# A change to a kernel

A Trainium2 kernel in Tile. Each change is traced through the code before it is run; then its result is given, and at the end why.

## The inputs

From the reference program:

~~~python
kernel_name = 'mk_seq_postln_d4_jaxref_r8_78e143'
~~~

The reference program's inputs, by name, type and shape:

~~~text
L0_attn_x: float32 [1, 1024, 256]
L0_attn_Wq: float32 [256, 2048]
L0_attn_Wk: float32 [256, 512]
L0_attn_Wv: float32 [256, 512]
L0_attn_Wo: float32 [2048, 256]
L0_attn_lam: float32 [16]
L0_ffn_Wr: float32 [256, 8]
L0_ffn_Wg: float32 [8, 256, 256]
L0_ffn_Wu: float32 [8, 256, 256]
L0_ffn_Wd: float32 [8, 256, 256]
L1_attn_Wq: float32 [256, 2048]
L1_attn_bq: float32 [2048]
L1_attn_Wk: float32 [256, 2048]
L1_attn_bk: float32 [2048]
L1_attn_Wv: float32 [256, 2048]
L1_attn_bv: float32 [2048]
L1_attn_Wo: float32 [2048, 256]
L1_attn_bo: float32 [256]
L1_ffn_w_gate_up: float32 [2048, 256]
L1_ffn_w_proj: float32 [256, 1024]
L2_attn_W_qkv: float32 [768, 256]
L2_attn_W_proj: float32 [256, 256]
L2_ffn_gate_W_packed: int32 [2048, 128]
L2_ffn_gate_scales: float32 [2048, 8]
L2_ffn_up_W_packed: int32 [2048, 128]
L2_ffn_up_scales: float32 [2048, 8]
L2_ffn_down_W_packed: int32 [256, 1024]
L2_ffn_down_scales: float32 [256, 64]
L3_attn_Wq: float32 [2048, 256]
L3_attn_Wk: float32 [512, 256]
L3_attn_Wv: float32 [512, 256]
L3_attn_Wo: float32 [256, 2048]
L3_attn_q_scale: float32 [128]
L3_attn_k_scale: float32 [128]
L3_ffn_router_w: float32 [64, 256]
L3_ffn_gate_up_proj: float32 [64, 128, 256]
L3_ffn_down_proj: float32 [64, 256, 64]
L3_ffn_shared_gate_w: float32 [64, 256]
L3_ffn_shared_up_w: float32 [64, 256]
L3_ffn_shared_down_w: float32 [256, 64]
L3_ffn_shared_expert_gate_w: float32 [1, 256]
~~~

## The kernel

This version passes the check below. Parts that the changes do not touch are left out, as marked.

~~~python
import math
from contextlib import ExitStack, contextmanager
import ml_dtypes
import numpy as np
import concourse.bass as bass
import concourse.tile as tile
from concourse import mybir
from concourse._compat import with_exitstack
from concourse.masks import make_causal_mask, make_identity
F32 = mybir.dt.float32
BF16 = mybir.dt.bfloat16
I32 = mybir.dt.int32
# ... lines 13 to 16 left out
P = 128
T = 1024
NT = T // P
D = 256
NC = D // P
HALF = 512
PAD = 64
NEG = -1e30
LN_EPS = 1e-5
class Kit:
    def __init__(self, ctx, tc):
        self.tc, self.nc = tc, tc.nc
        self.count = 0
        sizes = {
            "const": 1, "state": 1, "w": 10, "st": 16,
        }
        self.pools = {
            n: ctx.enter_context(tc.tile_pool(name=n, bufs=b)) for n, b in sizes.items()
        }
        self.constants()
    @contextmanager
    def scope(self, wide=2, **sizes):
        sizes = sizes or dict(q=5, k=5, v=12, pt=3, p4=4, ot=6, t2=8)
        with ExitStack() as ctx:
            for n, b in sizes.items():
                self.pools[n] = ctx.enter_context(
                    self.tc.tile_pool(name=f"{n}_{self.count}", bufs=b, reuse_waits="tile")
# ... lines 44 to 52 left out
    def tile(self, pool, shape, dtype=F32, tag=None, bufs=None):
        self.count += 1
        tag = tag or pool
        return self.pools[pool].tile(
            list(shape), dtype, tag=tag, name=f"{tag}_{self.count}", bufs=bufs
        )
    def wide(self):
        return self.tile("wide", [P, 2 * HALF])
    def bank(self):
        return self.tile("bank", [P, HALF])
    def weights(self, shape, source):
        t = self.tile("w", shape)
        self.nc.sync.dma_start(out=t, in_=source)
        return t
    def constants(self):
        nc = self.nc
        def const(tag, shape, dtype=F32):
            return self.tile("const", shape, dtype, tag)
        self.ident = const("ident", [P, P])
# ... lines 72 to 76 left out
        for h in range(2):
            rows = slice(h * 64, h * 64 + 64)
            nc.gpsimd.memset(mask, 0.0)
            for first in range(2):
                sides = ((h * 64 - 1, 1, -1), (PAD - h * 64, -1, 1))
                for base, step, mult in ((-PAD, 1, 0),) if first else sides:
# ... lines 83 to 86 left out
                for b in range(2):
                    if first == 0:
                        nc.gpsimd.tensor_copy(self.near[rows, b], mask[rows])
                    if first == 0 or b == 0:
                        nc.gpsimd.tensor_copy(self.near_first[rows, b], mask[rows])
        self.same = const("same", [P, P], BF16)
        for h in (0, 64):
            rows = slice(h, h + 64)
            nc.gpsimd.tensor_copy(
                self.same[rows].rearrange("p (a n) -> p a n", a=2),
                self.ident[rows, rows].unsqueeze(1).to_broadcast([64, 2, 64]),
            )
        self.ones = const("ones", [P, 1])
        nc.gpsimd.memset(self.ones, 1.0)
        self.blocks = const("blocks", [P, P], BF16)
        nc.gpsimd.memset(self.blocks, 0.0)
        for h in (0, 64):
            nc.gpsimd.memset(self.blocks[h : h + 64, h : h + 64], 1.0)
        iota = const("iota_i", [P, 8], I32)
        nc.gpsimd.iota(iota, pattern=[[1, 8]], base=0, channel_multiplier=0)
        self.iota8 = const("iota", [P, 8])
        nc.gpsimd.tensor_copy(self.iota8, iota)
        self.eps = {}
        for e in (LN_EPS, float(np.finfo(np.float32).eps), 1e-6, 128e-6):
            self.eps[e] = const(f"eps{len(self.eps)}", [P, 1])
            nc.gpsimd.memset(self.eps[e], e)
# ... lines 113 to 118 stand in the diff
        for c in range(NC):
            self.nc.tensor.matmul(
                out, lhsT=weight(c), rhs=self.xcols(c, lo, n), start=c == 0, stop=c == NC - 1
            )
    def project_rows(self, out, weight, lo, n=P):
        for c in range(NC):
            self.nc.tensor.matmul(
                out, lhsT=self.xcols(c, lo, n), rhs=weight(c), start=c == 0, stop=c == NC - 1
            )
    def transpose_x(self, split=False):
        for t in range(0, NT, 2):
            ps = self.bank()
            for c in range(NC):
                for i in range(2):
                    at = (c * 2 + i) * P
                    cols = slice(c, D, 2) if split else slice(c * P, (c + 1) * P)
                    self.nc.tensor.transpose(
                        ps[:, at : at + P], self.x[:, t + i, cols], self.ident
                    )
            self.nc.vector.tensor_copy(
                self.xT[:, :, PAD + t * P : PAD + (t + 2) * P],
                ps.rearrange("p (c n) -> p c n", c=NC),
            )
    def layernorm(self):
        nc = self.nc
        stats = self.tile("st", [P, NT, 2])
        for t in range(NT):
            six = self.tile("st", [P, 6])
            nc.vector.bn_stats(six, self.x[:, t, :])
            nc.vector.bn_aggr(stats[:, t, :], six)
        rstd = self.rsqrt(stats[:, :, 1], NT, LN_EPS)
        for t in range(NT):
            nc.vector.tensor_scalar(
# ... lines 152 to 171 stand in the diff
            top = low
        probs = self.tile("p4", [P, 2 * HALF])
        nc.scalar.activation(
# ... lines 175 to 183 stand in the diff
            ps = self.bank()
            for i in range(n):
                self.nc.tensor.transpose(
                    ps[:, i * P : (i + 1) * P],
                    probs[:, (lo + i) * P : (lo + i + 1) * P], self.ident,
                )
            self.nc.scalar.copy(
                pts[lo // 4][:, :n, slot * P : (slot + 1) * P],
                ps[:, : n * P].rearrange("p (b q) -> p b q", b=n),
            )
    def scores(self, query, key, n):
        s = self.wide()
        for lo in range(0, n, HALF):
            m = min(HALF, n - lo)
            self.nc.tensor.matmul(
# ... lines 199 to 218 stand in the diff
        for i, (size, gate, up, down, more) in enumerate(chunks):
            for half in range(2):
                g, u = self.bank()[:size], self.bank()[:size]
                self.project(g, gate, half * HALF, HALF)
                self.project(u, up, half * HALF, HALF)
                h = hidden(g, u, half, more)
                for m in range(NC):
                    nc.tensor.matmul(
                        acc[m][:, half * HALF : (half + 1) * HALF],
                        lhsT=down[:, m * P : (m + 1) * P], rhs=h,
                        start=i == 0, stop=i == count - 1,
                    )
        return acc
    def add_ffn(self, acc, scale=None):
        nc = self.nc
        yT = []
        for m in range(NC):
            y = self.tile("p4", [P, T])
            for half in range(2):
                cols = slice(half * HALF, (half + 1) * HALF)
                (nc.scalar.copy if half else nc.vector.tensor_copy)(y[:, cols], acc[m][:, cols])
            yT.append(y)
        for t in range(NT):
            ps = self.bank()[:, :D]
            for m in range(NC):
                nc.tensor.transpose(
                    ps[:, m * P : (m + 1) * P], yT[m][:, t * P : (t + 1) * P], self.ident
                )
            if scale is None:
                self.add_rows(t, ps)
            else:
                nc.vector.scalar_tensor_tensor(
                    self.x[:, t, :], ps, scale[:, t : t + 1], self.x[:, t, :],
                    ALU.mult, ALU.add,
                )
    def transpose_comb(self, parts, n):
        combT = self.tile("w", [3 * n, T], BF16)
        for half in range(2):
            ps = self.bank()[: 3 * n]
            for i in range(4):
                self.nc.tensor.transpose(
                    ps[:, i * P : (i + 1) * P],
                    parts[:, half * 4 + i].rearrange("p s e -> p (s e)"), self.ident,
# ... lines 262 to 264 left out
    def split3(self, parts, x, shape):
        nc = self.nc
        short = self.tile("st", shape, BF16, tag="short", bufs=2)
        for i in range(2):
            nc.vector.tensor_copy(short, x)
            nc.vector.tensor_copy(parts[i], short)
            nc.vector.tensor_tensor(parts[2], x, short, ALU.subtract)
            x = parts[2]
    def selector(self, n):
        t = self.tile("st", [3 * n, n], BF16, tag=f"select{n}", bufs=1)
        for i in range(3):
            cols = self.ident[: 3 * n, i * n : (i + 1) * n]
            if i == 0:
                self.nc.gpsimd.tensor_copy(t, cols)
# ... lines 279 to 284 stand in the diff
    wk, wq, wo = [None] * 2, [None] * 4, [None] * 4
    def load_keys(i):
        wk[i] = k.weights(
            [P, NC, 512],
            a["L0_attn_Wk"][:, i * 512 : (i + 1) * 512].rearrange("(c p) f -> p c f", p=P),
        )
    def load(g):
        cols = slice(g * 512, (g + 1) * 512)
        wq[g] = k.weights(
            [P, NC, 512], a["L0_attn_Wq"][:, cols].rearrange("(c p) f -> p c f", p=P)
        )
        wo[g] = k.weights(
            [P, 4, D], a["L0_attn_Wo"][cols, :].rearrange("(h p) m -> p h m", p=P)
        )
# ... lines 299 to 301 left out
    load(0)
    wv = k.weights([P, NC, 512], a["L0_attn_Wv"].rearrange("(c p) f -> p c f", p=P))
    lam = k.tile("rope", [P, 4, 2], tag="lam", bufs=1)
    for pair in range(2):
        nc.sync.dma_start(
            out=lam[pair * 64 : pair * 64 + 64],
            in_=a["L0_attn_lam"].rearrange("(g p r) -> g p r", g=4, p=2)[:, pair, :]
            .unsqueeze(0).to_broadcast([64, 4, 2]),
# ... lines 310 to 312 left out
    load(1)
    def rotated(weight, half, first, second, scale):
        parts = []
        for i in range(2):
            ps = k.bank()
            k.project(ps, lambda c: weight(i, c), half * HALF, HALF)
# ... lines 319 to 332 left out
    keys, queries = {}, {}
    def operands(g, half):
        if half == 0:
            keys[g] = [k.tile("k", [P, PAD + T]) for _ in range(2)]
            for kt in keys[g]:
                nc.gpsimd.memset(kt[:, :PAD], 0.0)
        cols = slice(PAD + half * HALF, PAD + (half + 1) * HALF)
# ... lines 340 to 343 left out
        queries[g, half] = [k.tile("q", [P, 8, 2, 64]) for _ in range(2)]
# ... lines 345 to 350 left out
    def make_values(t):
        vt = k.tile("v", [P, 512])
        ps = k.bank()
        k.project_rows(ps, lambda c: wv[:, c, :], t * P)
        nc.scalar.copy(vt, ps)
        odd.append(vt)
        vt = k.tile("v", [P, 512])
        if t == 0:
            nc.gpsimd.memset(vt[:64], 0.0)
        else:
            nc.sync.dma_start(out=vt[:64], in_=odd[t - 1][64:])
        nc.sync.dma_start(out=vt[64:], in_=odd[t][:64])
        even.append(vt)
    runs = [(g, half) for g in range(4) for half in range(2)]
    for _ in operands(*runs[0]):
        pass
    diffs = {}
    units = [(g, t) for g in range(4) for t in range(NT)]
    ahead = iter(())
    for i in range(len(units) + 2):
        if i < len(units):
            g, t = units[i]
            if t % 4 == 0:
                for _ in ahead:
                    pass
                at = i // 4 + 1
# ... lines 377 to 387 left out
def attn0_probs(k, t, g, queries, keys, lam):
    nc = k.nc
    sc = k.wide()
    for r in range(2):
        rows = slice(r * 64, r * 64 + 64)
# ... lines 393 to 398 left out
    sc = sc.rearrange("p (r f b n) -> p r f b n", r=2, f=2, b=2)
    for f in range(2):
        for b in range(2):
            for r in range(2):
                rows = slice(r * 64, r * 64 + 64)
# ... lines 404 to 409 left out
    st = k.tile("st", [P, 5, 8])
    top, total = st[:, 0, :], st[:, 1, :]
# ... lines 412 to 415 left out
    for r in range(2):
        for f in range(2):
            for b in range(2):
                at = r * 4 + f * 2 + b
                nc.scalar.activation(
                    e[:, r, f, b, :], sc[:, r, f, b, :], AF.Exp, bias=top[:, at : at + 1],
                    accum_out=total[:, at : at + 1],
                )
    by = total.rearrange("p (r f b) -> p r f b", r=2, f=2)
    factor, sums, norm = (st[:, 2 + i, :4].rearrange("p (r b) -> p r b", r=2) for i in range(3))
# ... lines 426 to 441 left out
    norm = st[:, 4, :4]
# ... lines 443 to 446 left out
def attn0_values(k, t, g, four, values, wo):
    nc = k.nc
    ps = k.bank()
    for i in range(4):
        nc.tensor.transpose(ps[:, i * P : (i + 1) * P], four[:, i, :], k.ident)
    pt = k.tile("pt", [P, 2, 2, P])
# ... lines 453 to 460 left out
    oT = k.tile("ot", [P, 4, 2, 64])
# ... lines 462 to 471 left out
def project_heads(k, b, oT, wo):
    y = k.bank()[:, :D]
    for h in range(4):
        k.nc.tensor.matmul(
            y, lhsT=oT[:, h * P : (h + 1) * P], rhs=wo[:, h, :], start=h == 0, stop=h == 3
        )
    k.add_rows(b, y)
def ffn0(k, a):
    nc = k.nc
    wr = k.weights([P, NC, 8], a["L0_ffn_Wr"].rearrange("(c p) e -> p c e", p=P))
    ps = k.bank()[:, : NT * 8].rearrange("p (t e) -> p t e", t=NT)
    for t in range(NT):
        k.project_rows(ps[:, t, :], lambda c: wr[:, c, :], t * P)
    logits, top, comb, other = (
        t.rearrange("p (t e) -> p t e", t=NT)
        for t in (k.tile("st", [P, NT * 8], tag="route", bufs=6) for _ in range(4))
    )
    nc.vector.tensor_copy(logits, ps)
    which = k.tile("st", [P, NT * 8], U32, tag="route", bufs=6)
# ... lines 491 to 494 left out
    st = k.tile("st", [P, 4, NT], tag="route", bufs=6)
# ... lines 496 to 511 left out
    parts = k.tile("t2", [P, NT, 3, 8])
# ... lines 513 to 515 left out
    def chunks():
        wd = None
        for e in range(8):
            gu = k.tile("w", [P, 2, NC, 256])
            for i, n in enumerate(("L0_ffn_Wg", "L0_ffn_Wu")):
                nc.sync.dma_start(out=gu[:, i], in_=a[n][e].rearrange("(c p) f -> p c f", p=P))
            if e % 2 == 0:
                rows = a["L0_ffn_Wd"][e : e + 2]
                wd = k.weights([P, 4, D], rows.rearrange("e (i p) h -> p (e i) h", p=P))
            for i in range(2):
                cols = slice(i * P, (i + 1) * P)
                yield (
                    P, lambda c, w=gu, s=cols: w[:, 0, c, s], lambda c, w=gu, s=cols: w[:, 1, c, s],
                    wd[:, (e % 2) * 2 + i, :], e,
                )
    def hidden(g, u, half, e):
        by = spread(k, select[:, e : e + 1].to_broadcast([24, P]), combT, half)
        s, h = k.tile("t2", [P, HALF]), k.tile("t2", [P, HALF])
        nc.scalar.activation(s, g, AF.Silu)
        nc.vector.scalar_tensor_tensor(h, s, 7.0, u, ALU.min, ALU.mult)
        nc.vector.tensor_tensor(h, by, h, ALU.mult)
        return h
    k.add_ffn(k.ffn(chunks(), 16, hidden))
def spread(k, select, combT, half):
    by = k.bank()[: select.shape[1]]
    k.nc.tensor.matmul(
        by, lhsT=select, rhs=combT[:, half * HALF : (half + 1) * HALF], start=True, stop=True
    )
    return by
def attn1(k, a):
    nc = k.nc
    scale = 1.0 / math.sqrt(128)
# ... lines 548 to 624 stand in the diff
    nc.sync.dma_start(out=raw, in_=source)
    raw = raw if len(shape) == 2 else raw.rearrange("p a b -> p (a b)")
    w, size, mean, wide = (k.tile("t2", [P, HALF], BF16, tag="t1", bufs=4) for _ in range(4))
    nc.vector.tensor_copy(w, raw)
    nc.scalar.activation(size, w, AF.Abs)
    ps = k.bank()
    nc.tensor.matmul(ps, lhsT=k.blocks, rhs=size, start=True, stop=True)
    least = float(ml_dtypes.bfloat16(1e-8))
    nc.vector.tensor_scalar(mean, ps, 1.0 / 64, least, ALU.mult, ALU.max)
    limit, above, below = (k.tile("t2", [P, HALF]) for _ in range(3))
    nc.vector.tensor_scalar(limit, mean, 257.0 / 512, None, ALU.mult)
# ... lines 636 to 640 left out
    nc.gpsimd.tensor_tensor(wide, w, wide, ALU.add)
    nc.gpsimd.tensor_copy(out, wide)
def ffn1(k, a):
    nc = k.nc
    squares = k.tile("p4", [P, T])
    def chunks():
        for j in range(2):
            gate, up = (k.tile("w", [P, NC, 512]) for _ in range(2))
            for i, w in ((0, gate), (2, up)):
                cols = slice((i + j) * 512, (i + j + 1) * 512)
                for c in range(NC):
                    rows = a["L1_ffn_w_gate_up"][c * P : (c + 1) * P, cols]
                    ternary(k, rows, [P, 512], w[:, c, :])
            down = k.tile("w", [P, 4, D])
            for i in range(0, 4, 2):
                rows = a["L1_ffn_w_proj"][(4 * j + i) * P : (4 * j + i + 2) * P, :]
                ternary(
                    k, rows.rearrange("(n p) h -> p n h", p=P), [P, 2, D],
                    down[:, i : i + 2, :].rearrange("p n h -> p (n h)"),
                )
            for i in range(4):
                cols = slice(i * P, (i + 1) * P)
# ... lines 663 to 666 left out
    def hidden(g, u, half, i):
        s, h = (k.tile("t2", [P, HALF]) for _ in range(2))
        nc.scalar.activation(s, g, AF.Silu)
        nc.vector.tensor_tensor(h, s, u, ALU.mult)
        cols = squares[:, half * HALF : (half + 1) * HALF]
        if i == 0:
            nc.gpsimd.tensor_tensor(cols, h, h, ALU.mult)
        else:
            sq = k.tile("t2", [P, HALF])
# ... lines 676 to 679 left out
    ps = k.bank()[:, :NT]
# ... lines 681 to 685 left out
    norm = k.rsqrt(ps, NT, float(np.finfo(np.float32).eps), 1.0 / 1024)
    k.add_ffn(acc, norm)
def attn2(k, a):
    nc = k.nc
    wq, wk = (
# ... lines 691 to 693 left out
    wv = k.weights([P, NC, D], a["L2_attn_Wv"].rearrange("(c p) f -> p c f", p=P))
    wo = k.weights([P, 4, D], a["L2_attn_W_proj"].rearrange("(h p) m -> p h m", p=P))
    mark = k.tile("const", [P, 1], tag="mark")
    nc.vector.tensor_reduce(mark, k.ident[:, 16::32], axis=AX.X, op=ALU.add)
    pick = k.tile("const", [P, P], tag="pick")
# ... lines 699 to 702 left out
    tops = [k.tile("const", [P, 4, P], tag=f"tops{i}") for i in range(2)]
    for t in tops:
        nc.gpsimd.memset(t, 0.0)
    queries, keys, values = [], [], []
    for ch in range(4):
        cols = slice(ch * P, (ch + 1) * P)
        qt, kt = k.tile("q", [P, T]), k.tile("k", [P, T])
# ... lines 710 to 720 left out
    for t in range(NT):
        vt = k.tile("v", [P, 16, 32])
        nc.gpsimd.memset(vt[:, :, 16:], 0.0)
        nc.gpsimd.memset(vt[:, :, 16:17], 1.0)
        ps = k.bank()[:, :D]
# ... lines 726 to 728 left out
    def rows(j):
        return slice(32 * j, 32 * j + 32)
    def maxima(ch, half, top):
        for s in range(4):
            b = 4 * half + s
            to = [top[:, s, pair * 64 + 16 : pair * 64 + 64 : 32] for pair in range(2)]
            st = k.tile("st", [P, 2, 2, 2]) if half else None
            for i, lo in enumerate((0, HALF)[: half + 1]):
                n = min(HALF, (b + 1) * P - lo)
                for pair in (1, 0):
                    part = st[:, pair, i, :] if half else to[pair]
                    sc = k.wide().rearrange("p (j n) -> p j n", j=2)
# ... lines 741 to 757 left out
        ps = k.bank()
        for s in range(4):
            nc.tensor.transpose(ps[:, s * P : (s + 1) * P], top[:, s, :], k.ident)
        cols = queries[ch][:, half * HALF : (half + 1) * HALF]
        nc.vector.tensor_tensor(cols, cols, ps, ALU.add)
        yield
    def attend(ch, half, out):
        def apply(b, pt):
            lo = max(0, b - 4 * half) * P
            for j in range(4):
                at = (4 * ch + j) * 32
                nc.tensor.matmul(
                    out[rows(j), lo:], lhsT=values[b][:, at : at + 32], rhs=pt[:, j, lo:],
                    start=b == 0, stop=b == 4 * half + 3,
                )
        before = None
        for b in range(4 * half + 4):
            diag = b - 4 * half
            lo = max(0, diag) * P
            pt = k.tile("pt", [P, 4, HALF])
            for pair in range(2):
                sc = k.wide().rearrange("p (j n) -> p j n", j=2)
                for i in range(2):
                    j = 2 * pair + i
                    nc.tensor.matmul(
                        sc[:, i, lo:], lhsT=keys[ch][rows(j), b * P : (b + 1) * P],
                        rhs=queries[ch][rows(j), half * HALF + lo : (half + 1) * HALF],
                        start=True, stop=True,
                    )
                two = pt[:, 2 * pair : 2 * pair + 2, :]
                nc.scalar.activation(two[:, :, lo:], sc[:, :, lo:], AF.Exp)
                if diag >= 0:
                    part = two[:, :, lo : lo + P]
                    nc.gpsimd.affine_select(
                        out=part, in_=part, compare_op=ALU.is_ge, fill=0.0, base=0,
                        pattern=[[0, 2], [1, P]], channel_multiplier=-1,
                    )
                yield
            if before:
                apply(*before)
            before = b, pt
        apply(*before)
    def finish(ch, half, out, outs):
        sums = k.tile("ot", [P, HALF])
        nc.scalar.copy(sums, out)
        ps = k.bank()
        nc.tensor.matmul(ps, lhsT=pick, rhs=sums, start=True, stop=True)
        inv = k.tile("t2", [P, HALF])
        nc.vector.reciprocal(inv, ps)
        nc.gpsimd.tensor_tensor(sums, sums, inv, ALU.mult)
        outs.append(sums)
        if ch < 3:
            return
        for s in range(4):
            y = k.bank()[:, :D]
            for i in range(4):
                nc.tensor.matmul(
                    y, lhsT=outs[i][:, s * P : (s + 1) * P], rhs=wo[:, i, :],
                    start=i == 0, stop=i == 3,
                )
            k.add_rows(4 * half + s, y)
    units = [(ch, half) for half in range(2) for ch in range(4)]
    outs = {0: [], 1: []}
    for _ in maxima(*units[0], tops[0]):
        pass
    for i, (ch, half) in enumerate(units):
        ahead = maxima(*units[i + 1], tops[(i + 1) % 2]) if i + 1 < len(units) else iter(())
        out = k.bank()
        for _ in attend(ch, half, out):
            next(ahead, None)
        for _ in ahead:
# ... lines 829 to 832 left out
    by = k.tile("t2", [P, HALF])
    nc.vector.tensor_scalar(by, scales, -0.25, None, ALU.mult)
    for i in range(2):
        c, s = (k.tile("t2", [P, HALF], I32) for _ in range(2))
        v, signed = (k.tile("t2", [P, HALF]) for _ in range(2))
# ... lines 838 to 849 left out
def ffn2(k, a):
    nc = k.nc
    def chunks():
        for j in range(4):
            cols = slice(j * 512, (j + 1) * 512)
            tiles = []
            for n in ("gate", "up"):
                packed = k.tile("t2", [P, HALF], I32)
                nc.sync.dma_start(out=packed, in_=a[f"L2_ffn_{n}_W_packed"][:, cols])
                scales = k.tile("t2", [P, HALF])
# ... lines 860 to 866 left out
            packed = k.tile("t2", [P, 2, D], I32)
# ... lines 868 to 873 left out
            scales = k.tile("t2", [P, 2, D])
            for n in range(2):
                rows = a["L2_ffn_down_scales"][(2 * j + n) * 8 : (2 * j + n + 1) * 8, :]
                nc.sync.dma_start(
                    out=scales[:, n, :], in_=rows.unsqueeze(1).to_broadcast([8, 16, D])
# ... lines 879 to 884 left out
            for n in range(2):
                for i in range(2):
                    units = slice(n * 256 + i, (n + 1) * 256, 2)
                    yield (
                        P, lambda c, w=tiles[0], s=units: w[:, c, s],
                        lambda c, w=tiles[1], s=units: w[:, c, s], down[:, i, n, :], None,
                    )
    def hidden(g, u, half, more):
        t, h = (k.tile("t2", [P, HALF]) for _ in range(2))
        nc.scalar.activation(t, g, AF.Square)
        nc.vector.tensor_scalar(t, t, 0.044715, 1.0, ALU.mult, ALU.add)
        nc.vector.tensor_tensor(t, g, t, ALU.mult)
        nc.scalar.activation(t, t, AF.Tanh, scale=0.7978845608028654)
        nc.vector.scalar_tensor_tensor(h, t, 1.0, g, ALU.add, ALU.mult)
        nc.vector.scalar_tensor_tensor(h, h, 0.5, u, ALU.mult, ALU.mult)
        return h
    k.add_ffn(k.ffn(chunks(), 16, hidden))
def attn3(k, a):
    nc = k.nc
    qs, ks = (k.tile("const", [P, 1], tag=n) for n in ("qs", "ks"))
    nc.sync.dma_start(out=qs, in_=a["L3_attn_q_scale"])
    nc.sync.dma_start(out=ks, in_=a["L3_attn_k_scale"])
    wk, wv = (
# ... lines 908 to 995 stand in the diff
    ws = k.tile("const", [P, NC], tag="ws")
    nc.sync.dma_start(out=ws, in_=a["L3_ffn_shared_expert_gate_w"])
    logits, gate = k.bank().rearrange("p (t e) -> p t e", t=NT), k.bank()[:, :NT]
    for t in range(NT):
        k.project_rows(logits[:, t, :], lambda c: wr[:, c, :], t * P)
    for t in range(NT):
        k.project_rows(gate[:, t : t + 1], lambda c: ws[:, c : c + 1], t * P)
    st = k.tile("st", [P, 3, NT])
    low, total, inv = (st[:, i, :] for i in range(3))
    probs, rest = (k.tile("t2", [P, NT, 64]) for _ in range(2))
    comb = k.tile("p4", [P, NT, 2, 33])
    shape = [P, NT, 64]
    nc.vector.tensor_reduce(low, logits, axis=AX.X, op=ALU.max, negate=True)
    nc.vector.tensor_tensor(probs, logits, low.unsqueeze(2).to_broadcast(shape), ALU.add)
    nc.scalar.activation(probs, probs, AF.Exp)
    nc.vector.tensor_reduce(total, probs, axis=AX.X, op=ALU.add)
    nc.vector.reciprocal(inv, total)
    nc.vector.tensor_tensor(probs, probs, inv.unsqueeze(2).to_broadcast(shape), ALU.mult)
    for t in range(NT):
        top = k.tile("st", [P, 8])
        nc.vector.max(top, probs[:, t, :])
        nc.vector.match_replace(rest[:, t, :], top, probs[:, t, :], 0.0)
    nc.vector.tensor_tensor(probs, probs, rest, ALU.subtract)
    nc.vector.tensor_reduce(total, probs, axis=AX.X, op=ALU.add)
    nc.vector.reciprocal(inv, total)
    nc.vector.tensor_tensor(
        comb[:, :, :, :32], probs.rearrange("p t (g e) -> p t g e", g=2),
        inv.unsqueeze(2).unsqueeze(3).to_broadcast([P, NT, 2, 32]), ALU.mult,
# ... lines 1024 to 1028 left out
        parts = k.tile("p4", [P, NT, 3, 33])
# ... lines 1030 to 1032 left out
    def chunks():
        gu = wd = None
        for p in range(32):
            if p % 2 == 0:
                gu = k.weights(
                    [P, NC, 512],
# ... lines 1039 to 1042 left out
            if p % 4 == 0:
                wd = k.weights([P, 4, D], a["L3_ffn_down"][:, p * D : (p + 4) * D])
            at = (p % 2) * 256
            yield (
                P, lambda c, w=gu, s=slice(at, at + P): w[:, c, s],
                lambda c, w=gu, s=slice(at + P, at + 2 * P): w[:, c, s], wd[:, p % 4, :], p,
            )
        gu = k.weights([P, NC, P], a["L3_ffn_shared_gate_up"].rearrange("(c p) f -> p c f", p=P))
        wd = k.weights([64, D], a["L3_ffn_shared_down"])
        yield (64, lambda c: gu[:, c, :64], lambda c: gu[:, c, 64:], wd, 32)
    chosen = [None]
    def hidden(g, u, half, p):
        n = g.shape[0]
        group, at = (1, 32) if n == 64 else (p // 16, p % 16 * 2)
        if half == 0:
            chosen[0] = k.tile("t2", [99, n], BF16, tag="t1", bufs=4)
            nc.gpsimd.tensor_copy(
                chosen[0].rearrange("r (e u) -> r e u", u=64),
                select[:, at : at + n // 64].unsqueeze(2).to_broadcast([99, n // 64, 64]),
            )
        by = spread(k, chosen[0], combT[group], half)
        s, h = (k.tile("t2", [P, HALF])[:n] for _ in range(2))
        nc.scalar.activation(s, g, AF.Silu)
        nc.vector.tensor_tensor(h, s, u, ALU.mult)
        nc.vector.tensor_tensor(h, by, h, ALU.mult)
        return h
    k.add_ffn(k.ffn(chunks(), 33, hidden))
STAGES = (attn0, ffn0, attn1, ffn1, attn2, ffn2, attn3, ffn3)
# ... lines 1071 to 1077 stand in the diff
    k = Kit(ctx, tc)
    nc = tc.nc
    nc.sync.dma_start(out=k.x, in_=a["L0_attn_x"].rearrange("(t p) d -> p t d", p=P))
    for stage in STAGES:
        with k.scope(**SCOPES.get(stage, {})):
            k.transpose_x(split=stage is ffn2)
            stage(k, a)
            k.layernorm()
    nc.sync.dma_start(out=out.rearrange("(t p) d -> p t d", p=P), in_=k.x)
def rope_tables():
    inv = (1.0 / 10000.0 ** (np.arange(0, 128, 2, dtype=np.float32) / np.float32(128))).astype(
        np.float32
    )
    angle = inv[:, None] * np.arange(T, dtype=np.float32)[None, :]
    cos, sin = np.cos(angle).astype(np.float32), np.sin(angle).astype(np.float32)
    return np.concatenate([cos, cos]), np.concatenate([sin, sin])
def laid_out(inputs):
    a = {n: np.asarray(v) for n, v in inputs.items()}
    a["L0_attn_x"] = a["L0_attn_x"].reshape(T, D)
    a["rope_cos"], a["rope_sin"] = rope_tables()
    wq = a["L0_attn_Wq"].reshape(D, 8, 2, 2, 64)
    a["L0_attn_Wq"] = wq.transpose(0, 1, 3, 2, 4).reshape(D, 2048)
    wk = a["L0_attn_Wk"].reshape(D, 4, 2, 1, 64)
    a["L0_attn_Wk"] = np.broadcast_to(wk, (D, 4, 2, 2, 64)).reshape(D, 1024)
    for n in ("bq", "bk"):
        a[f"L1_attn_{n}"] = a[f"L1_attn_{n}"].reshape(16, P).T
    for n in ("w_gate_up", "w_proj"):
        a[f"L1_ffn_{n}"] = a[f"L1_ffn_{n}"].T
    qkv = a.pop("L2_attn_W_qkv")
    for i, n in enumerate(("Wq", "Wk", "Wv")):
        a[f"L2_attn_{n}"] = qkv[i * D : (i + 1) * D].T
# ... lines 1109 to 1147 left out
~~~

## The check

Each version is built for the chip and then run in the instruction-level simulator with its race detector on. The run must end, and the outputs must be finite and agree with the reference within bounds. A version can fail by a data race, a semaphore race, a deadlock, NaN or inf, wrong values, a read of memory that it has not written, or a refusal by the build. The simulator fills memory that was never written with NaN and refuses most reads of bytes that still belong to an earlier tile. Tile gives a tile its slot at its first write; tiles of one tag take their slots in the order in which the code first writes them, while other ready work may be reordered; a deadlock over slots is found when the kernel is built.

## Change 1, to the kernel above

~~~diff
--- before.py
+++ after.py
@@ -113,6 +113,9 @@
         self.x = self.tile("state", [P, NT, D], tag="x")
         self.xT = self.tile("state", [P, NC, PAD + T], tag="xT")
         nc.gpsimd.memset(self.xT[:, :, :PAD], 0.0)
+    def in_order(self):
+        e = mybir.EngineType
+        return self.tc.manual_schedule(engines={e.PE, e.Activation, e.DVE, e.Pool})
     def xcols(self, c, lo, n):
         return self.xT[:, c, PAD + lo : PAD + lo + n]
     def project(self, out, weight, lo, n):
@@ -152,20 +155,20 @@
                 self.x[:, t, :], self.x[:, t, :], stats[:, t, 0:1], rstd[:, t : t + 1],
                 ALU.subtract, ALU.mult,
             )
-    def rsqrt(self, v, n, eps, scale=1.0):
-        r = self.tile("st", [P, n])
+    def rsqrt(self, v, n, eps, scale=1.0, tag=None):
+        r = self.tile("st", [P, n], tag=tag, bufs=tag and 4)
         self.nc.scalar.activation(r, v, AF.Sqrt, bias=self.eps[eps], scale=scale)
         self.nc.vector.reciprocal(r, r)
         return r
     def add_rows(self, t, y):
         self.nc.vector.tensor_tensor(self.x[:, t, :], y, self.x[:, t, :], ALU.add)
-    def softmax(self, scores, n, scale=None):
+    def exp_scores(self, scores, n, scale=None):
         nc = self.nc
         nc.vector.tensor_tensor(
             scores[:, n - P : n], scores[:, n - P : n], self.causal, ALU.add
         )
-        st = self.tile("st", [P, 4])
-        top, total, inv, low = (st[:, i : i + 1] for i in range(4))
+        st = self.tile("st", [P, 3])
+        top, total, low = (st[:, i : i + 1] for i in range(3))
         nc.vector.tensor_reduce(top, scores[:, :n], axis=AX.X, op=ALU.max, negate=True)
         if scale is not None:
             nc.vector.tensor_tensor(low, top, scale, ALU.mult)
@@ -175,9 +178,10 @@
             probs[:, :n], scores[:, :n], AF.Exp, bias=top,
             scale=1.0 if scale is None else scale, accum_out=total,
         )
-        nc.vector.reciprocal(inv, total)
-        nc.gpsimd.tensor_scalar(probs[:, :n], probs[:, :n], inv, 1.0, ALU.mult, ALU.mult)
-        return probs
+        return probs, total
+    def norm_probs(self, probs, n, total):
+        self.nc.vector.reciprocal(total, total)
+        self.nc.gpsimd.tensor_scalar(probs[:, :n], probs[:, :n], total, 1.0, ALU.mult, ALU.mult)
     def transpose_probs(self, probs, blocks, pts, slot):
         for lo in range(0, blocks, 4):
             n = min(4, blocks - lo)
@@ -199,20 +203,6 @@
                 s[:, lo : lo + m], lhsT=query, rhs=key(lo, m), start=True, stop=True
             )
         return s
-    def attend_queries(self, out, half, query, key, value):
-        first = 4 * half
-        pts = [self.tile("pt", [P, 4, HALF]) for _ in range(half + 1)]
-        for s in range(4):
-            blocks = first + s + 1
-            sc = self.scores(query(first + s), key, blocks * P)
-            probs = self.softmax(sc, blocks * P)
-            self.transpose_probs(probs, blocks, pts, s)
-        for b in range(first + 4):
-            lo = max(0, b - first) * P
-            self.nc.tensor.matmul(
-                out[:, lo:], lhsT=value(b), rhs=pts[b // 4][:, b % 4, lo:],
-                start=b == 0, stop=b == first + 3,
-            )
     def ffn(self, chunks, count, hidden):
         nc = self.nc
         acc = [self.wide() for _ in range(NC)]
@@ -279,6 +269,37 @@
             else:
                 self.nc.gpsimd.tensor_tensor(t, t, cols, ALU.add)
         return t
+class Pipe:
+    def __init__(self, k):
+        self.k, self.first, self.second, self.rest, self.queued = k, None, None, [], []
+    def unit(self, query, key, blocks, pts, slot, scale=None):
+        self.advance((query, key, blocks, pts, slot, scale))
+    def then(self, steps):
+        self.queued.append([3, steps])
+    def advance(self, new=None):
+        k = self.k
+        if self.first:
+            k.norm_probs(*self.first[:3])
+        if new:
+            query, key, blocks, pts, slot, scale = new
+            sc = k.scores(query, key, blocks * P)
+        if self.second:
+            probs, n, _, pts_, slot_ = self.second
+            k.transpose_probs(probs, n // P, pts_, slot_)
+        self.second = self.first
+        self.first = None
+        if new:
+            probs, inv = k.exp_scores(sc, blocks * P, scale)
+            self.first = (probs, blocks * P, inv, pts, slot)
+        for q in self.queued:
+            q[0] -= 1
+        while self.queued and self.queued[0][0] <= 0:
+            self.rest.append(self.queued.pop(0)[1])
+        while self.rest and next(self.rest[0], self) is self:
+            self.rest.pop(0)
+    def finish(self):
+        while self.first or self.second or self.queued or self.rest:
+            self.advance()
 def attn0(k, a):
     nc = k.nc
     table = k.tile("rope", [P, 2, T])
@@ -548,77 +569,123 @@
     bq, bk = (k.tile("const", [P, 16], tag=n) for n in ("bq", "bk"))
     nc.sync.dma_start(out=bq, in_=a["L1_attn_bq"])
     nc.sync.dma_start(out=bk, in_=a["L1_attn_bk"])
-    wq = [
-        k.weights(
-            [P, NC, 512],
-            a["L1_attn_Wq"][:, i * 512 : (i + 1) * 512].rearrange("(c p) f -> p c f", p=P),
-        )
-        for i in range(4)
-    ]
-    bo = k.tile("t2", [P, D])
-    nc.sync.dma_start(out=bo, in_=a["L1_attn_bo"].unsqueeze(0).to_broadcast([P, D]))
-    for g in range(4):
+    wq, ws, queries, keys, values = [], {}, {}, {}, {}
+    def load(g):
         cols = slice(g * 512, (g + 1) * 512)
         wk, wv = (
             k.weights([P, NC, 512], a[n][:, cols].rearrange("(c p) f -> p c f", p=P))
             for n in ("L1_attn_Wk", "L1_attn_Wv")
         )
         wo = k.weights([P, 4, D], a["L1_attn_Wo"][cols, :].rearrange("(h p) m -> p h m", p=P))
-        bv = k.tile("t2", [P, 512])
+        bv = k.tile("bv", [P, 512])
         nc.sync.dma_start(out=bv, in_=a["L1_attn_bv"][cols].unsqueeze(0).to_broadcast([P, 512]))
-        queries = [k.tile("q", [P, T]) for _ in range(4)]
-        for j in range(16):
-            ps = k.bank()[:, :256]
-            k.project(
-                ps, lambda c: wq[j // 4][:, c, (j % 4) * P : (j % 4 + 1) * P], g * 256, 256
-            )
+        ws[g] = wk, wv, wo, bv
+    for i in range(4):
+        wq.append(
+            k.weights(
+                [P, NC, 512],
+                a["L1_attn_Wq"][:, i * 512 : (i + 1) * 512].rearrange("(c p) f -> p c f", p=P),
+            )
+        )
+    load(0)
+    bo = k.tile("bv", [P, D], tag="bo", bufs=1)
+    nc.sync.dma_start(out=bo, in_=a["L1_attn_bo"].unsqueeze(0).to_broadcast([P, D]))
+    def make_queries(g, j):
+        if j == 0:
+            queries[g] = k.tile("q", [P, 4, T])
+        ps = k.bank()[:, :256]
+        k.project(ps, lambda c: wq[j // 4][:, c, (j % 4) * P : (j % 4 + 1) * P], g * 256, 256)
+        nc.vector.tensor_scalar(
+            queries[g].rearrange("p h (t j) -> p h t j", j=16)[:, :, :, j],
+            ps.rearrange("p (h t) -> p h t", h=4), bq[:, j : j + 1], scale, ALU.add, ALU.mult,
+        )
+    def make_keys(g, h, half):
+        if half == 0:
+            keys[g, h] = k.tile("k", [P, T])
+        ps, at = k.bank(), 4 * g + h
+        k.project(ps, lambda c: ws[g][0][:, c, h * P : (h + 1) * P], half * HALF, HALF)
+        nc.scalar.activation(
+            keys[g, h][:, half * HALF : (half + 1) * HALF], ps, AF.Identity,
+            bias=bk[:, at : at + 1],
+        )
+    def make_values(g, t):
+        vt = values[g, t] = k.tile("v", [P, 512])
+        ps = k.bank()
+        k.project_rows(ps, lambda c: ws[g][1][:, c, :], t * P)
+        nc.vector.tensor_tensor(vt, ps, ws[g][3], ALU.add)
+    pieces = []
+    for g in range(4):
+        pieces += [(make_queries, g, j) for j in range(16)]
+        pieces += [(make_keys, g, 0, 0)]
+        pieces += [(make_values, g, t) for t in range(4)]
+        pieces += [(make_keys, g, 0, 1)]
+        pieces += [(make_keys, g, h, half) for h in (1, 2, 3) for half in range(2)]
+        pieces += [(make_values, g, t) for t in range(4, 8)]
+    done = set()
+    def project_next():
+        piece = pieces.pop(0)
+        piece[0](*piece[1:])
+        done.add(piece)
+    def ensure(*piece):
+        while piece not in done:
+            project_next()
+    units = [(g, h, half, s) for g in range(4) for h in range(4) for half in range(2) for s in range(4)]
+    outs = {}
+    def add_up(g, half):
+        for s in range(4):
+            y = k.bank()[:, :D]
             for h in range(4):
-                nc.vector.tensor_scalar(
-                    queries[h].rearrange("p (t j) -> p t j", j=16)[:, :, j],
-                    ps[:, h * 64 : (h + 1) * 64], bq[:, j : j + 1], scale, ALU.add, ALU.mult,
-                )
-        keys = []
-        for h in range(4):
-            kt = k.tile("k", [P, T])
-            at = 4 * g + h
-            for half in range(2):
-                ps = k.bank()
-                k.project(ps, lambda c: wk[:, c, h * P : (h + 1) * P], half * HALF, HALF)
-                nc.scalar.activation(
-                    kt[:, half * HALF : (half + 1) * HALF], ps, AF.Identity,
-                    bias=bk[:, at : at + 1],
-                )
-            keys.append(kt)
-        values = []
-        for t in range(NT):
-            vt = k.tile("v", [P, 512])
-            ps = k.bank()
-            k.project_rows(ps, lambda c: wv[:, c, :], t * P)
-            nc.vector.tensor_tensor(vt, ps, bv, ALU.add)
-            values.append(vt)
-        for half in range(2):
-            outs = []
-            for h in range(4):
-                ps = k.bank()
-                k.attend_queries(
-                    ps, half,
-                    lambda b: queries[h][:, b * P : (b + 1) * P],
-                    lambda lo, n: keys[h][:, lo : lo + n],
-                    lambda b: values[b][:, h * P : (h + 1) * P],
-                )
-                oT = k.tile("ot", [P, HALF])
-                nc.vector.tensor_copy(oT, ps)
-                outs.append(oT)
-            for s in range(4):
-                y = k.bank()[:, :D]
-                for h in range(4):
-                    nc.tensor.matmul(
-                        y, lhsT=outs[h][:, s * P : (s + 1) * P], rhs=wo[:, h, :],
-                        start=h == 0, stop=h == 3,
-                    )
-                k.add_rows(4 * half + s, y)
-                if g == 0:
-                    k.add_rows(4 * half + s, bo)
+                nc.tensor.matmul(
+                    y, lhsT=outs[g, h, half][:, s * P : (s + 1) * P], rhs=ws[g][2][:, h, :],
+                    start=h == 0, stop=h == 3,
+                )
+            k.add_rows(4 * half + s, y)
+            if g == 0:
+                k.add_rows(4 * half + s, bo)
+            if s % 2:
+                yield
+    def attend(g, h, half, pts):
+        out = k.bank()
+        for b in range(4 * half + 4):
+            lo = max(0, b - 4 * half) * P
+            nc.tensor.matmul(
+                out[:, lo:], lhsT=values[g, b][:, h * P : (h + 1) * P],
+                rhs=pts[b // 4][:, b % 4, lo:], start=b == 0, stop=b == 4 * half + 3,
+            )
+            if b % 2:
+                yield
+        oT = outs[g, h, half] = k.tile("ot", [P, HALF])
+        nc.vector.tensor_copy(oT, out)
+        if h == 3:
+            yield from add_up(g, half)
+    with k.in_order():
+        pipe = Pipe(k)
+        for g, h, half, s in units:
+            if (h, half, s) == (0, 0, 1) and g < 3:
+                load(g + 1)
+            if s == 0:
+                ensure(make_queries, g, 15)
+                ensure(make_keys, g, h, half)
+                pts = [k.tile("pt", [P, 4, HALF]) for _ in range(half + 1)]
+            blocks = 4 * half + s + 1
+            pipe.unit(
+                queries[g][:, h, (blocks - 1) * P : blocks * P],
+                lambda lo, n: keys[g, h][:, lo : lo + n], blocks, pts, s,
+            )
+            for _ in range(2):
+                if not pieces or pieces[0][1] > g + 1:
+                    break
+                mine = pieces[0][1] == g
+                if pieces[0][0] is make_values and pieces[0][2] >= 4 and g:
+                    if not mine or (h, half) == (0, 0):
+                        break
+                project_next()
+                if not mine:
+                    break
+            if s == 3:
+                ensure(make_values, g, 4 * half + 3)
+                pipe.then(attend(g, h, half, pts))
+        pipe.finish()
 def ternary(k, source, shape, out):
     nc = k.nc
     raw = k.tile("t2", shape)
@@ -908,88 +975,136 @@
         k.weights([P, NC, 512], a[n].rearrange("(c p) f -> p c f", p=P))
         for n in ("L3_attn_Wk", "L3_attn_Wv")
     )
-    raw = [k.tile("pt", [P, 4, 512]) for _ in range(2)]
-    total = k.tile("st", [P, 32])
-    for t in range(NT):
+    ws = {}
+    def load(g):
+        cols = slice(g * 512, (g + 1) * 512)
+        wq = k.weights(
+            [P, NC, 512], a["L3_attn_Wq"][:, cols].rearrange("(c p) f -> p c f", p=P)
+        )
+        ws[g] = wq, k.weights(
+            [P, 4, D], a["L3_attn_Wo"][cols, :].rearrange("(h p) m -> p h m", p=P)
+        )
+    load(0)
+    ones = k.tile("const", [P, 32], tag="ones32")
+    nc.gpsimd.memset(ones, 1.0)
+    raw, total, keys, values, queries, factors = {}, {}, {}, {}, {}, {}
+    def make_rows(t):
+        half = t // 4
+        if t % 4 == 0:
+            raw[half], total[half] = k.tile("raw", [P, 4, 512]), k.tile("st", [P, 16])
         ps = k.bank()
         k.project_rows(ps, lambda c: wk[:, c, :], t * P)
-        rows = raw[t // 4][:, t % 4, :]
+        rows = raw[half][:, t % 4, :]
         nc.vector.tensor_copy(rows, ps)
-        waste = k.tile("t2", [P, P])
+        waste = k.tile("t2", [P, P], tag="waste", bufs=2)
         for h in range(4):
             nc.scalar.activation(
-                waste, ps[:, h * P : (h + 1) * P], AF.Square,
-                accum_out=total[:, t * 4 + h : t * 4 + h + 1],
-            )
-    norm = k.rsqrt(total, 32, 1e-6, 1.0 / 128)
-    for i in range(2):
-        heads = raw[i].rearrange("p t (h d) -> p (t h) d", h=4)
-        nc.vector.tensor_tensor(
-            heads, heads, norm[:, i * 16 : (i + 1) * 16].unsqueeze(2).to_broadcast([P, 16, P]),
-            ALU.mult,
-        )
-    keys = []
-    for h in range(4):
-        kt = k.tile("k", [P, T])
-        for i in range(2):
-            ps = k.bank()
-            for t in range(4):
-                nc.tensor.transpose(
-                    ps[:, t * P : (t + 1) * P], raw[i][:, t, h * P : (h + 1) * P], k.ident
-                )
-            nc.scalar.activation(kt[:, i * HALF : (i + 1) * HALF], ps, AF.Copy, scale=ks)
-        keys.append(kt)
-    values = []
-    for t in range(NT):
-        vt = k.tile("v", [P, 512])
+                waste, rows[:, h * P : (h + 1) * P], AF.Square,
+                accum_out=total[half][:, t % 4 * 4 + h : t % 4 * 4 + h + 1],
+            )
+    def norm_rows(half):
+        norm = k.rsqrt(total[half], 16, 1e-6, 1.0 / 128)
+        heads = raw[half].rearrange("p t (h d) -> p (t h) d", h=4)
+        nc.gpsimd.tensor_tensor(
+            heads, heads, norm.unsqueeze(2).to_broadcast([P, 16, P]), ALU.mult
+        )
+    def make_keys(half, h):
+        if half == 0:
+            keys[h] = k.tile("k", [P, T])
+        ps = k.bank()
+        for t in range(4):
+            nc.tensor.transpose(
+                ps[:, t * P : (t + 1) * P], raw[half][:, t, h * P : (h + 1) * P], k.ident
+            )
+        nc.scalar.activation(
+            keys[h][:, half * HALF : (half + 1) * HALF], ps, AF.Copy, scale=ks
+        )
+    def make_values(t):
+        vt = values[t] = k.tile("v", [P, 512])
         ps = k.bank()
         k.project_rows(ps, lambda c: wv[:, c, :], t * P)
         nc.vector.tensor_copy(vt, ps)
-        values.append(vt)
-    for g in range(4):
-        cols = slice(g * 512, (g + 1) * 512)
-        wq = k.weights(
-            [P, NC, 512], a["L3_attn_Wq"][:, cols].rearrange("(c p) f -> p c f", p=P)
-        )
-        wo = k.weights([P, 4, D], a["L3_attn_Wo"][cols, :].rearrange("(h p) m -> p h m", p=P))
-        queries = []
-        sums = k.bank()[:, :32]
+    squares = {}
+    def make_queries(g, half, h):
+        qt = queries[g, half, h] = k.tile("q", [P, HALF])
+        ps = k.bank()
+        k.project(ps, lambda c: ws[g][0][:, c, h * P : (h + 1) * P], half * HALF, HALF)
+        nc.vector.tensor_scalar(qt, ps, qs, None, ALU.mult)
+        squares[h] = k.tile("t2", [P, HALF])
+        nc.scalar.activation(squares[h], ps, AF.Square)
+    def make_factors(g, half):
+        ps = k.bank()
         for h in range(4):
-            qt = k.tile("q", [P, T])
-            for half in range(2):
-                ps = k.bank()
-                k.project(ps, lambda c: wq[:, c, h * P : (h + 1) * P], half * HALF, HALF)
-                sq = k.tile("t2", [P, HALF])
-                nc.scalar.activation(sq, ps, AF.Square)
-                nc.vector.tensor_scalar(
-                    qt[:, half * HALF : (half + 1) * HALF], ps, qs, None, ALU.mult
-                )
-                for s in range(4):
-                    at = (half * 4 + s) * 4 + h
-                    nc.tensor.matmul(
-                        sums[:, at : at + 1], lhsT=sq[:, s * P : (s + 1) * P], rhs=k.ones,
-                        start=True, stop=True,
+            nc.tensor.matmul(
+                ps[32 * h : 32 * h + 32], lhsT=ones, rhs=squares[h], start=True, stop=True
+            )
+        sums = k.tile("t2", [P, HALF], tag="sums", bufs=1)
+        nc.scalar.copy(sums, ps)
+        ps = k.bank()
+        for s in range(4):
+            nc.tensor.transpose(
+                ps[:, s * P : (s + 1) * P], sums[:, s * P : (s + 1) * P], k.ident
+            )
+        factors[g, half] = k.rsqrt(ps[:, ::32], 16, 128e-6, tag="factor")
+    pieces = [(make_rows, t) for t in range(4)]
+    pieces += [(make_values, t) for t in range(4)]
+    pieces += [(norm_rows, 0)]
+    pieces += [(make_queries, 0, 0, h) for h in range(4)]
+    pieces += [(make_keys, 0, h) for h in range(4)]
+    pieces += [(make_factors, 0, 0)]
+    pieces += [(make_rows, t) for t in range(4, 8)] + [(norm_rows, 1)]
+    pieces += [(make_values, t) for t in range(4, 8)]
+    pieces += [(make_queries, 0, 1, h) for h in range(4)]
+    pieces += [(make_keys, 1, h) for h in range(4)]
+    pieces += [(make_factors, 0, 1)]
+    for g in range(1, 4):
+        for half in range(2):
+            pieces += [(make_queries, g, half, h) for h in range(4)] + [(make_factors, g, half)]
+    done = set()
+    def project_next():
+        piece = pieces.pop(0)
+        piece[0](*piece[1:])
+        done.add(piece)
+    def ensure(*piece):
+        while piece not in done:
+            project_next()
+    def attend(g, b, pts):
+        out = k.bank()
+        for i in range(b + 1):
+            nc.tensor.matmul(
+                out, lhsT=values[i][:, g * P : (g + 1) * P], rhs=pts[i // 4][:, i % 4, :],
+                start=i == 0, stop=i == b,
+            )
+            if i % 2:
+                yield
+        oT = k.tile("ot", [P, HALF])
+        nc.vector.tensor_copy(oT, out)
+        yield
+        project_heads(k, b, oT, ws[g][1])
+    with k.in_order():
+        pipe = Pipe(k)
+        count = 0
+        for g in range(4):
+            for b in range(NT):
+                if b == 1 and g < 3:
+                    load(g + 1)
+                ensure(make_factors, g, b // 4)
+                pts = [k.tile("pt", [P, 4, HALF]) for _ in range(b // 4 + 1)]
+                for h in range(4):
+                    pipe.unit(
+                        queries[g, b // 4, h][:, b % 4 * P : (b % 4 + 1) * P],
+                        lambda lo, n: keys[g][:, lo : lo + n], b + 1, pts, h,
+                        factors[g, b // 4][:, b % 4 * 4 + h : b % 4 * 4 + h + 1],
                     )
-            queries.append(qt)
-        factor = k.rsqrt(sums, 32, 128e-6)
-        for b in range(NT):
-            pts = [k.tile("pt", [P, 4, HALF]) for _ in range(b // 4 + 1)]
-            for h in range(4):
-                sc = k.scores(
-                    queries[h][:, b * P : (b + 1) * P],
-                    lambda lo, n: keys[g][:, lo : lo + n], (b + 1) * P,
-                )
-                probs = k.softmax(sc, (b + 1) * P, factor[:, b * 4 + h : b * 4 + h + 1])
-                k.transpose_probs(probs, b + 1, pts, h)
-            out = k.bank()
-            for i in range(b + 1):
-                nc.tensor.matmul(
-                    out, lhsT=values[i][:, g * P : (g + 1) * P], rhs=pts[i // 4][:, i % 4, :],
-                    start=i == 0, stop=i == b,
-                )
-            oT = k.tile("ot", [P, HALF])
-            nc.vector.tensor_copy(oT, out)
-            project_heads(k, b, oT, wo)
+                    count += 1
+                    late = pieces and pieces[0][0] in (make_queries, make_factors)
+                    if late and pieces[0][1] > 0:
+                        if count % 2 and b > 1 and pieces[0][1] <= g + 1:
+                            project_next()
+                    elif pieces:
+                        project_next()
+                pipe.then(attend(g, b, pts))
+        pipe.finish()
 def ffn3(k, a):
     nc = k.nc
     wr = k.weights([P, NC, 64], a["L3_ffn_router_w"].rearrange("(c p) e -> p c e", p=P))
@@ -1071,7 +1186,9 @@
 POOLS = dict(q=5, k=5, v=12, pt=3, p4=4, ot=6, t2=8)
 SCOPES = {
     attn0: dict(wide=2, rope=1, k=4, v=16, q=4, t=4, e=3, diff=4, pt=3, ot=3),
+    attn1: dict(q=2, k=5, v=12, pt=3, p4=3, ot=9, bv=2),
     attn2: dict(wide=3, **POOLS),
+    attn3: dict(q=12, k=4, v=8, pt=3, p4=3, ot=3, t2=4, raw=2),
 }
 @with_exitstack
 def four_layers(ctx: ExitStack, tc: tile.TileContext, a, out):
~~~

### Trace

1. Hunks in diff order.
 - `in_order` adds `manual_schedule` for PE, Activation, DVE and Pool.
 - `rsqrt` gains a tag with 4 buffers. `softmax` splits into `exp_scores` and `norm_probs`, with `st` now [P, 3]. `attend_queries` goes.
 - `Pipe` delays normalisation by one unit, transposes by two, and attends by a count of 3.
 - attn1 is rewritten: `q` is [P, 4, T], `bv` is a new pool, and projections become `pieces`.
 - attn3 is rewritten: pools `raw`, `q` of [P, HALF], tags `waste`, `sums`, `factor`, `ones32`.
 - SCOPES gives attn1 and attn3 their own pool sizes; both have `pt=3`.

2. `Pipe` by hand. Unit i is scored and exponentiated in advance i. Advance i+1 runs `k.norm_probs(*self.first[:3])`, and advance i+2 runs `transpose_probs`, because `self.second = self.first` follows the transposes. Steps queued after unit i drop 3, 2, 1, 0 and start at the end of advance i+3, one after the last transposes. `next(self.rest[0], self) is self` pops only an exhausted generator. The key lambdas are called at once in `k.scores`, so late binding of `g, h` does no harm. `finish` drains all four lists. Data order holds.

3. Do the attn1 rings fit in program order?
 - `pt`: half 0 uses one tile and half 1 two. Units 0-3 fill a; units 4-7 fill b0 and b1, first written in advance 6. Tile c is written in advance 10, and a's last read is in advance 7. The next pair comes in advance 14, and b's reads end in advance 13. Three slots hold.
 - `add_up` makes h=3, half 1 two advances longer. The following half-0 attend then reads in the 6th and 7th advances after that attend's start, while the slot is next asked for in the 8th. It holds.
 - `v`: values t >= 4 of a later g wait for (h, half) past (0, 0). At u=4 the old values 0-5 have been read (advances 2 to 4). It holds.
 - `k`: for g=0, `make_keys(1, 2, 0)` falls at u31, long after keys[0, 1] is finished at u15. `ot`: the 10th write reuses a tile that `add_up(g, 0)` has read.
 - `w`: load(2) at g=1 waits for wo[0], read by `add_up(0, 1)` early in g=1; keys of g=2 come near u22. No cycle.

4. Space in attn1: q 32768, k 20480, v 24576, pt 24576, p4 12288, ot 18432, bv 4096, bo 1024, which is 138240 bytes. The old scope took 20480+20480+24576+24576+16384+12288+16384 = 135168, so growth is 3072. Weights take 40960 and state 8192+8704. `const` and `st` come to about 15 KiB, but some shapes are in left-out lines. The sum is near 206 KiB against the roughly 208 KiB the Trainium skill gives for SBUF. It appears to fit; exact closure is not possible.

5. attn3 operands. `ps[32 * h : 32 * h + 32]` with `ones` [P, 32] writes quadrant h, and the Trainium skill's PSUM page makes the `has_written` clear per bank and quadrant, so four starts do not disturb one another. After the transposes, `ps[:, ::32]` has index s*4+h, matching `b % 4 * 4 + h`. `norm_rows` on gpsimd touches SBUF only. `squares` uses four `t2` slots, read by `make_factors` before the next group. `q=12`: (3, 1, 0) is written after (2, 0, 0) is last read. These close.

6. `pt` in attn3. `pts = [k.tile("pt", [P, 4, HALF]) for _ in range(b // 4 + 1)]`: for b >= 4 every group has two tiles, and groups b=4..7 follow each other. Are three slots enough? With g=0, b=4 is units 16-19 and b=5 is units 20-23. b=4's attend is queued after unit 19 and first steps at the end of advance 22. Unit 20's transposes are earlier in advance 22, and with 6 blocks they fill both b=5 tiles. b=4 holds two slots and b=5's first takes the third (b=3's tile was read out by advance 19). The copy to b=5's second tile needs b=4's `pts[0]` freed, after attend i=2,3. `if i % 2: yield` puts i=0,1 in advance 22 and i=2,3 at the end of advance 23.

7. Can PE get there while Activation waits at that copy? A late release alone is no cycle, so the banks decide. Each `wide` is two 2 KiB banks; with `wide=2` four of eight banks go to it, so `bank` has at most four, whatever the left-out sizing line says. In advance 22:
 - unit 20's lo=0 bank is copied and freed;
 - its lo=4 bank is held by the stuck copy;
 - attend's `out` holds a second.
 Then the piece: the count after unit 22 is 23, which is odd, with b=5. The first 36 pieces end with the `ensure` at b=4, and units 16, 18 and 20 take queries (1, 0, 0), (1, 0, 1) and (1, 0, 2), so unit 22 runs `make_queries(1, 0, 3)`. Its `nc.scalar.activation(squares[h], ps, AF.Square)` sits behind the stuck copy, so a third bank is held.

8. Advance 23 on PE: `scores` gets its `wide` slot, since exp of unit 21 precedes the stuck copy. Unit 21's transposes follow: its probabilities were normalised in advance 22, and lo=0 takes the fourth bank, whose copy is also behind the stuck one. The lo=4 pass needs a fifth. Three held banks are freed only through Activation; `out` is freed by `nc.vector.tensor_copy(oT, out)`, which needs later matmuls. PE cannot pass to attend i=2,3, the only release of the slot Activation needs. The cycle is closed.

9. Could reordering break it? `with k.in_order():` names both engines, and their traced order is the one followed above. If only one global program order were kept, the copy would be stuck even sooner. DVE offers no way out: the next `norm_probs` reciprocal needs the exponent queued behind the copy.

10. Weighing: attn1's rings and the data flow close. The space total is close but appears to fit. The attn3 `pt` ring with three slots, against two consecutive two-tile groups, four banks and a projection in between, locks whatever the timing. The forecast is that the build finds a slot deadlock in attn3 around g=0, b=5.

Verdict before the run: it deadlocks (chance of passing: 10 in 100).

### Result

The version deadlocked.

~~~text
DeadlockException: Deadlock detected!
Tile pt_2708_10486 (needed by I-10556, InstTensorCopy from kernel.py::194) is waiting for a slot of tag 'pt' of pool 'pt_2509' (bufs=3); all of that tag's slots are held by pt_2679_10384, pt_2680_10385, pt_2707_10485.
Tile bank_2735_10584 (needed by I-10585, InstMatmult from kernel.py::190) is waiting for a slot of tag 'bank' of pool 'bank_2509' (bufs=4); all of that tag's slots are held by bank_2726_10553, bank_2729_10563, bank_2731_10567, bank_2734_10578.
If the tiles on a line above must be live at the same time, raise bufs= for their tag or give some of them another tag.
  line 1261, in kernel: with tile.TileContext(nc) as tc:
~~~

## Trying a fix

Steps 6 to 8 found it: pt_2708 is b=5's second tile, refused while b=4's pair and pt_2707 hold all three slots of pool pt_2509; bank_2735 is the fifth bank, behind four held ones. `pt=3` in attn3's SCOPES line is the fault: two overlapping pairs need four.

~~~diff
--- before.py
+++ after.py
@@ -1189,5 +1189,5 @@
     attn1: dict(q=2, k=5, v=12, pt=3, p4=3, ot=9, bv=2),
     attn2: dict(wide=3, **POOLS),
-    attn3: dict(q=12, k=4, v=8, pt=3, p4=3, ot=3, t2=4, raw=2),
+    attn3: dict(q=12, k=4, v=8, pt=4, p4=3, ot=3, t2=4, raw=2),
 }
 @with_exitstack
~~~

b=5's pair now finds two free slots. For g=0, b=6 first writes in advance 26, after b=4's reads end in 24; b=7 writes in 30, after b=5's end in 28. Other printed attn3 rings close in traced order. The extra 8192 bytes bring its scope to 136192, tag buffers included, below attn1's 138240. The remaining risk is the total in left-out lines, or wrong values or a race that the deadlock hid. Chance of passing: 83 in 100.

The patched version passed the check.

The run confirms that a fourth `pt` slot in attn3 ends the deadlock and that no second fault that the check finds was hidden behind it; the patched version was not run on a chip. The patch cures the fault for the check. It adds no order and keeps the whole pipeline; it gives up 8192 bytes per partition while attn3's pools are open. attn1's `pt=3` stays and passes, as step 3 found.

## Why change 1 failed

The rule is that slots deadlock when a first write waits for a release that, in its engine's kept order, stands behind an instruction that waits, directly or through other rings, for that same write; a late release alone is no cycle, as step 7 says. With four banks and this order, attn3 therefore needs slots for two pairs. The rule comes from Tile giving a slot at the first write and from `in_order` fixing the sequence of each engine it names. Before the change, a block's value matmuls stood ahead of the next block's transposes, so three slots were enough.

On a chip. The build stops while the instructions are being ordered, so no program exists and nothing reaches a chip.

The trace in hindsight. The forecast before the run was right. Step 6 decided it: "b=4 holds two slots and b=5's first takes the third", with the release at the end of advance 23. Steps 7 and 8 supplied the bank half, and the message bears it out.

The inference of four banks, made without the left-out sizing line, is settled by `bufs=4`. Step 4's total rests partly on left-out shapes; the patched version, with the same attn1 sizes, settles that it fits. Step 9's remark that one global order would stick "even sooner" was not run.

To carry over. When a pipeline delays the reads of a ring's tiles past the next unit's first writes, count the tiles live at the unit kinds that follow each other (here two two-tile blocks, not one and two), then follow each engine's fixed order to the matmul that releases the slot, counting the PSUM banks held on the way.
